# Move the boundary between the two halves of the expert block list from five pairs to six, and re-space the last pair's routing work inside the expert loop

A Trainium2 kernel in raw Bass, reviewed for correctness before it was run.

## The reference

~~~python
import numpy as np
import jax
import jax.numpy as jnp
def _softmax(x, axis=-1):
    return jax.nn.softmax(x, axis=axis)
def _gelu(x):
    return jax.nn.gelu(x, approximate=True)
def _silu(x):
    return jax.nn.silu(x)
def _sigmoid(x):
    return jax.nn.sigmoid(x)
def _layernorm(x, axis=-1, eps=1e-05):
    m = jnp.mean(x, axis=axis, keepdims=True)
    v = jnp.var(x, axis=axis, keepdims=True)
    return (x - m) / jnp.sqrt(v + eps)
def _scatter_add(tgt, idx, src, axis=0):
    return tgt.at[idx].add(src)
def _segment_sum(src, seg, n):
    return jax.ops.segment_sum(src, seg, n)
kernel_name = 'mk_conv_attn_hybrid_d2_conv_nchw512_r4_95f944'
def setup_inputs(seed: int=0):
    np.random.seed(seed)
    _w = jnp.asarray
    def _rec_inputs():
        import jax
        import jax.numpy as jnp
        _gk = jax.random.key(seed)
        x = -0.000125 + 0.9999 * jax.random.normal(jax.random.fold_in(_gk, 1), (16, 128, 16, 16), jnp.float32)
        return x
    x = _rec_inputs()
    def _L0_conv_setup():
        import jax, jax.numpy as jnp
        import numpy as np
        B, C, H, W, K = (16, 128, 16, 16, 7)
        LN_EPS = 1e-05
        key = jax.random.key(seed)
        ks = jax.random.split(key, 6)
        x = jax.random.normal(ks[0], (B, C, H, W), dtype=jnp.float32)
        K_w = jax.random.normal(ks[1], (K * K, C), dtype=jnp.float32) * 0.02
        K_b = jnp.zeros((K * K,), dtype=jnp.float32)
        conv0_w = jax.random.normal(ks[2], (C, C), dtype=jnp.float32) * 0.02
        conv0_b = jnp.zeros((C,), dtype=jnp.float32)
        ln_w = jnp.ones((C, K, K), dtype=jnp.float32)
        ln_b = jnp.zeros((C, K, K), dtype=jnp.float32)
        conv1_w = jax.random.normal(ks[3], (C, C), dtype=jnp.float32) * 0.02
        conv1_b = jnp.zeros((C,), dtype=jnp.float32)
        return {'x': x, 'K_w': K_w, 'K_b': K_b, 'conv0_w': conv0_w, 'conv0_b': conv0_b, 'ln_w': ln_w, 'ln_b': ln_b, 'conv1_w': conv1_w, 'conv1_b': conv1_b}
    _L0_conv_all = _L0_conv_setup()
    _L0_conv_in = {k: v for k, v in _L0_conv_all.items() if k in ('K_w', 'K_b', 'conv0_w', 'conv0_b', 'ln_w', 'ln_b', 'conv1_w', 'conv1_b')}
    del _L0_conv_all
    def _L1_attn_setup():
        import jax, jax.numpy as jnp
        import numpy as np
        key = jax.random.key(seed)
        x = jax.random.normal(key, (8, 512, 128), dtype=jnp.float32)
        return {'x': x}
    _L1_attn_all = _L1_attn_setup()
    _L1_attn_in = {k: v for k, v in _L1_attn_all.items() if k in ()}
    del _L1_attn_all
    def _L1_ffn_setup():
        import jax, jax.numpy as jnp
        import numpy as np
        B, S, D = (4, 512, 128)
        E, H, K = (8, 256, 2)
        def _moe_forward(x, router_w, router_b, w1, b1, wg, bg, wv, bv, w2, b2):
            b, s, d = x.shape
            xf = x.reshape(-1, d)
            T = xf.shape[0]
            scores = xf @ router_w + router_b
            probs = jax.nn.softmax(scores, axis=-1)
            topk_p, topk_i = jax.lax.top_k(probs, K)
            gates = jnp.zeros((T, E), xf.dtype).at[jnp.arange(T)[:, None], topk_i].set(topk_p)
            h = jnp.einsum('td,edh->teh', xf, w1) + b1[None]
            gated = jax.nn.silu(jnp.einsum('teh,ehf->tef', h, wg) + bg[None]) * (jnp.einsum('teh,ehf->tef', h, wv) + bv[None])
            y = jnp.einsum('tef,efd->ted', gated, w2) + b2[None]
            out = jnp.einsum('ted,te->td', y, gates)
            return out.reshape(b, s, d)
        key = jax.random.key(seed)
        ks = jax.random.split(key, 8)
        s_in = 0.02
        return {'x': jax.random.normal(ks[0], (B, S, D), jnp.float32), 'router_w': jax.random.normal(ks[1], (D, E), jnp.float32) * s_in, 'router_b': jnp.zeros((E,), jnp.float32), 'w1': jax.random.normal(ks[2], (E, D, H), jnp.float32) * s_in, 'b1': jnp.zeros((E, H), jnp.float32), 'wg': jax.random.normal(ks[3], (E, H, H), jnp.float32) * s_in, 'bg': jnp.zeros((E, H), jnp.float32), 'wv': jax.random.normal(ks[4], (E, H, H), jnp.float32) * s_in, 'bv': jnp.zeros((E, H), jnp.float32), 'w2': jax.random.normal(ks[5], (E, H, D), jnp.float32) * s_in, 'b2': jnp.zeros((E, D), jnp.float32)}
    _L1_ffn_all = _L1_ffn_setup()
    _L1_ffn_in = {k: v for k, v in _L1_ffn_all.items() if k in ('router_w', 'router_b', 'w1', 'b1', 'wg', 'bg', 'wv', 'bv', 'w2', 'b2')}
    del _L1_ffn_all
    return {'x': x, 'L0_conv_K_w': _L0_conv_in['K_w'], 'L0_conv_K_b': _L0_conv_in['K_b'], 'L0_conv_conv0_w': _L0_conv_in['conv0_w'], 'L0_conv_conv0_b': _L0_conv_in['conv0_b'], 'L0_conv_ln_w': _L0_conv_in['ln_w'], 'L0_conv_ln_b': _L0_conv_in['ln_b'], 'L0_conv_conv1_w': _L0_conv_in['conv1_w'], 'L0_conv_conv1_b': _L0_conv_in['conv1_b'], 'L1_ffn_router_w': _L1_ffn_in['router_w'], 'L1_ffn_router_b': _L1_ffn_in['router_b'], 'L1_ffn_w1': _L1_ffn_in['w1'], 'L1_ffn_b1': _L1_ffn_in['b1'], 'L1_ffn_wg': _L1_ffn_in['wg'], 'L1_ffn_bg': _L1_ffn_in['bg'], 'L1_ffn_wv': _L1_ffn_in['wv'], 'L1_ffn_bv': _L1_ffn_in['bv'], 'L1_ffn_w2': _L1_ffn_in['w2'], 'L1_ffn_b2': _L1_ffn_in['b2']}
def reference(x, L0_conv_K_w, L0_conv_K_b, L0_conv_conv0_w, L0_conv_conv0_b, L0_conv_ln_w, L0_conv_ln_b, L0_conv_conv1_w, L0_conv_conv1_b, L1_ffn_router_w, L1_ffn_router_b, L1_ffn_w1, L1_ffn_b1, L1_ffn_wg, L1_ffn_bg, L1_ffn_wv, L1_ffn_bv, L1_ffn_w2, L1_ffn_b2):
    import jax
    import jax.numpy as jnp
    def _L0_conv_ref(x, K_w, K_b, conv0_w, conv0_b, ln_w, ln_b, conv1_w, conv1_b):
        import jax, jax.numpy as jnp
        import numpy as np
        B, C, H, W, K = (16, 128, 16, 16, 7)
        LN_EPS = 1e-05
        b, c, h, w = x.shape
        kk = K_w.shape[0]
        k = int(round(kk ** 0.5))
        hw = h * w
        query = x.reshape(b, c, hw)
        key = jnp.einsum('bchw,oc->bohw', x, K_w) + K_b[None, :, None, None]
        key = key.reshape(b, kk, hw).transpose(0, 2, 1)
        key = jax.nn.softmax(key, axis=1)
        filters = jnp.einsum('bcn,bnk->bck', query, key).reshape(b, c, k, k)
        filters = jnp.einsum('bcij,oc->boij', filters, conv0_w) + conv0_b[None, :, None, None]
        mean = jnp.mean(filters, axis=(1, 2, 3), keepdims=True)
        var = jnp.var(filters, axis=(1, 2, 3), keepdims=True)
        filters = (filters - mean) * jax.lax.rsqrt(var + LN_EPS)
        filters = filters * ln_w[None] + ln_b[None]
        filters = jax.nn.relu(filters)
        filters = jnp.einsum('bcij,oc->boij', filters, conv1_w) + conv1_b[None, :, None, None]
        wgt = filters.reshape(b * c, 1, k, k)
        x_r = x.reshape(1, b * c, h, w)
        pad = k // 2
        out = jax.lax.conv_general_dilated(x_r, wgt, window_strides=(1, 1), padding=[(pad, pad), (pad, pad)], feature_group_count=b * c, dimension_numbers=('NCHW', 'OIHW', 'NCHW'))
        return out.reshape(b, c, h, w)
    def _L1_attn_ref(x):
        import jax, jax.numpy as jnp
        import numpy as np
        q = jnp.tanh(x)
        scale = 1.0 / jnp.sqrt(jnp.asarray(x.shape[-1], dtype=x.dtype))
        scores = jnp.einsum('bsd,btd->bst', q, q) * scale
        a = jax.nn.softmax(scores, axis=-1)
        return jnp.einsum('bst,btd->bsd', a, x)
    def _L1_ffn_ref(x, router_w, router_b, w1, b1, wg, bg, wv, bv, w2, b2):
        import jax, jax.numpy as jnp
        import numpy as np
        B, S, D = (4, 512, 128)
        E, H, K = (8, 256, 2)
        def _moe_forward(x, router_w, router_b, w1, b1, wg, bg, wv, bv, w2, b2):
            b, s, d = x.shape
            xf = x.reshape(-1, d)
            T = xf.shape[0]
            scores = xf @ router_w + router_b
            probs = jax.nn.softmax(scores, axis=-1)
            topk_p, topk_i = jax.lax.top_k(probs, K)
            gates = jnp.zeros((T, E), xf.dtype).at[jnp.arange(T)[:, None], topk_i].set(topk_p)
            h = jnp.einsum('td,edh->teh', xf, w1) + b1[None]
            gated = jax.nn.silu(jnp.einsum('teh,ehf->tef', h, wg) + bg[None]) * (jnp.einsum('teh,ehf->tef', h, wv) + bv[None])
            y = jnp.einsum('tef,efd->ted', gated, w2) + b2[None]
            out = jnp.einsum('ted,te->td', y, gates)
            return out.reshape(b, s, d)
        return _moe_forward(x, router_w, router_b, w1, b1, wg, bg, wv, bv, w2, b2)
    def _gn(v, G=32, eps=1e-05):
        B_, C_, H_, W_ = v.shape
        g = v.reshape(B_, G, C_ // G, H_, W_)
        m = jnp.mean(g, axis=(2, 3, 4), keepdims=True)
        s = jnp.var(g, axis=(2, 3, 4), keepdims=True)
        return ((g - m) / jnp.sqrt(s + eps)).reshape(v.shape)
    def _ln_c(v, eps=1e-06):
        m = jnp.mean(v, axis=1, keepdims=True)
        s = jnp.var(v, axis=1, keepdims=True)
        return (v - m) / jnp.sqrt(s + eps)
    def _ln_t(v, eps=1e-05):
        m = jnp.mean(v, axis=-1, keepdims=True)
        s = jnp.var(v, axis=-1, keepdims=True)
        return (v - m) / jnp.sqrt(s + eps)
    def _to_tokens(v):
        B_, C_, H_, W_ = v.shape
        return v.reshape(B_, C_, H_ * W_).transpose(0, 2, 1)
    def _from_tokens(t, like):
        B_, C_, H_, W_ = like.shape
        return t.transpose(0, 2, 1).reshape(B_, C_, H_, W_)
    x = x + _L0_conv_ref(_gn(x), L0_conv_K_w, L0_conv_K_b, L0_conv_conv0_w, L0_conv_conv0_b, L0_conv_ln_w, L0_conv_ln_b, L0_conv_conv1_w, L0_conv_conv1_b)
    t = _to_tokens(x)
    t = t + _L1_attn_ref(_ln_t(t))
    t = t + _L1_ffn_ref(_ln_t(t), L1_ffn_router_w, L1_ffn_router_b, L1_ffn_w1, L1_ffn_b1, L1_ffn_wg, L1_ffn_bg, L1_ffn_wv, L1_ffn_bv, L1_ffn_w2, L1_ffn_b2)
    x = _from_tokens(t, x)
    return x
_drawn_inputs = setup_inputs
def setup_inputs(seed=0):
    import zlib
    import numpy as np
    out = dict(_drawn_inputs(seed))
    spreads = {'L0_conv_K_b': (0.0, 2.0),
     'L0_conv_conv0_b': (0.0, 0.1),
     'L0_conv_ln_w': (1.0, 0.2),
     'L0_conv_ln_b': (0.0, 0.1),
     'L0_conv_conv1_b': (0.0, 0.1),
     'L1_ffn_router_b': (0.0, 0.8),
     'L1_ffn_b1': (0.0, 0.8),
     'L1_ffn_bg': (0.0, 0.8),
     'L1_ffn_bv': (0.0, 0.8),
     'L1_ffn_b2': (0.0, 2.0)}
    factors = {'L1_ffn_router_w': 5.451,
     'L1_ffn_w1': 8.0,
     'L1_ffn_wg': 8.0,
     'L1_ffn_wv': 8.0,
     'L1_ffn_w2': 8.0}
    for name, (base, spread) in spreads.items():
        noise = np.random.default_rng([zlib.crc32(name.encode()), seed]).standard_normal(out[name].shape)
        drawn = base * np.exp(spread * noise) if base else spread * noise
        out[name] = jnp.asarray(drawn.astype(out[name].dtype))
    for name, factor in factors.items():
        out[name] = (out[name] * factor).astype(out[name].dtype)
    return out
~~~

## The kernel before

This version passed the check below.

Parts that the change does not touch are left out, as marked.

~~~python
from contextlib import ExitStack
import numpy as np
import concourse.bass as bass
from concourse import mybir
F32 = mybir.dt.float32
BF16 = mybir.dt.bfloat16
F32R = mybir.dt.float32r
U32 = mybir.dt.uint32
I32 = mybir.dt.int32
ALU = mybir.AluOpType
ACT = mybir.ActivationFunctionType
AX = mybir.AxisListType
P = 128
BATCH, C, SIDE_IN, TAPS = 16, 128, 16, 7
HW = SIDE_IN * SIDE_IN
KK = TAPS * TAPS
KKP = 64
GROUP = C // 32
PAIRS = BATCH // 2
CHUNKS = HW // P
TILES = 2 * CHUNKS
PAIR_TOKENS = 2 * HW
TOKENS = BATCH * HW
EXPERTS, HID = 8, 256
EPS = 1e-5
PAD = TAPS // 2
SIDE = SIDE_IN + PAD
FREQS = (SIDE * SIDE + 1) // 2
WIDE = 121
REST = FREQS - WIDE
IM_ROW = 64
BOTH = IM_ROW + REST
REGION = TOKENS + P
ROWS = EXPERTS * REGION + P
ROW = C + 4
SPLIT = 5
FULL = 2 * SPLIT * PAIR_TOKENS // P - (EXPERTS - 1)
EARLY = 2 * SPLIT * PAIR_TOKENS // P + EXPERTS - 1
BLOCKS = 2 * TOKENS // P + EXPERTS - 1
UPTO = (SPLIT, PAIRS)
RING = 14
SKIP = 1 << 20
def constants():
    k = np.arange(P)
    ident = np.eye(P)
    group = (k[:, None] // GROUP == k[None, :] // GROUP) / GROUP
    mean = np.full((P, P), 1.0 / (C * KK))
    before = (k[:, None] < k[None, :]).astype(np.float64)
    freq = [(0, 0)] + [(u, v) for u in range(SIDE) for v in range(SIDE)
                       if (u, v) < ((-u) % SIDE, (-v) % SIDE)]
    u, v = np.array(freq).T
    pos = np.arange(HW)
    angle = 2 * np.pi / SIDE * (np.outer(pos // SIDE_IN, u) + np.outer(pos % SIDE_IN, v))
    tap = np.arange(KK)
    shift = 2 * np.pi / SIDE * (np.outer(PAD - tap // TAPS, u) + np.outer(PAD - tap % TAPS, v))
    weight = np.where(np.arange(FREQS) == 0, 1.0, 2.0) / SIDE ** 2
    def both(top, bottom):
        gap = np.zeros((top.shape[0], IM_ROW - REST))
        return np.concatenate([top[:, WIDE:], gap, bottom[:, WIDE:]], 1)
    re, im = np.cos(angle), -np.sin(angle)
    fwd = np.concatenate([re[:, :WIDE], im[:, :WIDE], both(re, im)], 1)
    fwd = fwd.reshape(CHUNKS, P, -1).transpose(1, 0, 2).reshape(P, -1)
    re, im = np.cos(shift), -np.sin(shift)
    tapf = np.zeros((P, 2 * WIDE + 2 * BOTH))
# ... lines 65 to 71 left out
WIDTHS = {"ident": P, "group": P, "mean": P, "before": P, "fwd": CHUNKS * (2 * WIDE + BOTH),
          "tapf": 2 * WIDE + 2 * BOTH, "inv": 4 * HW}
STARTS = dict(zip(WIDTHS, np.cumsum([0] + list(WIDTHS.values())).tolist()))
CONST_COLS = sum(WIDTHS.values())
# ... lines 76 to 80 left out
def build(nc, a_in, out):
    ctx = ExitStack()
    def sb(name, shape, dt=F32):
        return ctx.enter_context(nc.sbuf_tensor(name, shape, dt))
    def sem(name):
        return ctx.enter_context(nc.semaphore(name))
    with ctx:
        rows_dram = nc.dram_tensor("rows_dram", (ROWS, ROW), F32, kind="Internal").ap()
        moe_dram = nc.dram_tensor("moe_dram", (2 * TOKENS, C), F32, kind="Internal").ap()
# ... lines 90 to 190 left out
        banks = [ctx.enter_context(nc.psum_tensor(f"bank{i}", [P, 512], F32)) for i in range(8)]
# ... lines 192 to 238 left out
        STAGES = 7
        rounds = PAIRS + STAGES - 3
        LAST = PAIRS - 1
        experts = expert_programs(sb, sem, out, dict(
            rows_dram=rows_dram, moe_dram=moe_dram, ident=ident, ident_mean=const[:, 0:2 * P], iota8=iota8, base=base,
            b2_all=b2_all, w_high=w_high, w_low=w_low, w2_all=w2_all, t2=t2, first=xt, banks=banks, sent=sent, ld_w2=ld_w2, ld_b2=ld_b2,
# ... lines 245 to 250 left out
        N, A, B, D, E = 0, 1, 2, 4, 5
        CC = 3
# ... lines 253 to 260 left out
        with nc.Block() as block:
            @block.sync
            def _(sp):
# ... lines 264 to 300 left out
                sp.dma_start(b2_all[:, :], a_in["b2"].rearrange("e c -> (e c)").partition_broadcast(P)).then_inc(ld_b2, 16)
                experts["sync"](sp)
            @block.gpsimd
            def _(pool):
# ... lines 305 to 313 left out
                pool.wait_ge(iota_ready, 4)
                experts["constants"](pool)
                def dispatch(f, tiles):
                    for t in tiles:
                        for k in range(2):
                            pool.indirect_dma_start(
                                rows_dram, bass.IndirectOffsetOnAxis(ap=slot[:, f % 2, 2 * t + k:2 * t + k + 1], axis=0),
                                row[:, f % 2, t, k, :], None).then_inc(sent[f % 2], 16)
                for i in range(rounds):
                    n, a, b, c, d, e, f = stages(i)
                    if f is not None:
# ... lines 325 to 342 left out
                    if d is not None:
                        pool.wait_ge(ln2_var_done, d + 1)
                        after(pool, z2_done, d)
                        pool.tensor_tensor(ln2_rstd[:, :], ln2_var[:, :], minus_half[:, :], ALU.pow).then_inc(ln2_rstd_done, 1)
                dispatch(LAST - 1, range(1, TILES))
                def last_dispatch(t):
                    pool.wait_ge(row_done, PAIRS)
                    pool.wait_ge(row2_done, PAIRS)
                    dispatch(LAST, range(t, t + 1))
                experts["gpsimd"](pool, last_dispatch)
            @block.scalar
            def _(act):
# ... lines 355 to 366 left out
                def weights_exp(e):
                    act.wait_ge(lshift_done, e + 1)
                    after(act, row_done, e)
                    act.activation(lexp[:, :, :].rearrange("p t e -> p (t e)"),
                                   lshift[:, :, :].rearrange("p t e -> p (t e)"), ACT.Exp).then_inc(lexp_done, 1)
                for i in range(rounds):
                    n, a, b, c, d, e, _ = stages(i)
                    x = expert_in(i)
# ... lines 375 to 446 left out
                    if n is not None:
# ... lines 448 to 453 left out
                        last.then_inc(g_done, 1)
                experts["scalar"](act, lambda: router_input(LAST), lambda: second_row(LAST), lambda: weights_exp(LAST))
            @block.vector
            def _(dve):
# ... lines 458 to 511 left out
                def logits_of(e):
                    source = bank_t if e == LAST else bank_b
                    dve.wait_ge(logit_psum, e + 1)
                    dve.tensor_copy(logits[:, :, :].rearrange("p t e -> p (t e)"), source[:, 0:TILES * EXPERTS]).then_inc(logits_done, 1)
# ... lines 516 to 538 left out
                    dve.reduce_sum(lsum[:, :], lexp[:, :, :], AX.X).then_inc(route_step, 1)
                def exp_reciprocal_of(e):
                    dve.wait_ge(route_step, 7 * e + 4)
                    dve.reciprocal(lrec[:, :], lsum[:, :]).then_inc(route_step, 1)
                def weights_of(e):
                    dve.wait_ge(route_step, 7 * e + 5)
                    dve.tensor_tensor(row[:, e % 2, :, :, C], lexp[:, :, 0:2], spread(lrec[:, :], 2, 2), ALU.mult)
                def positions_of(e):
                    source = bank_t if e == LAST else bank_b
                    dve.wait_ge(rank_psum, e + 1)
                    after(dve, base_done, e)
                    dve.tensor_tensor(base[:, e + 1, :], base[:, e, :], source[:, 96:96 + EXPERTS], ALU.add).then_inc(base_done, 1)
                    dve.tensor_tensor(pos[:, :, :], source[:, 64:96].rearrange("p (t e) -> p t e", t=TILES),
                                      spread(base[:, e, :], 1, TILES), ALU.add).then_inc(pos_done, 1)
                def chosen_positions_of(e):
                    dve.wait_ge(pos_done, e + 1)
                    for k in range(2):
                        last = dve.tensor_tensor(posk[:, :, k, :], chosen[:, :, k, :], pos[:, :, :], ALU.mult)
                    last.then_inc(route_step, 1)
                def slots_of(e):
                    dve.wait_ge(route_step, 7 * e + 6)
                    dve.reduce_sum(slotf[:, :], posk[:, :, :, :].rearrange("p t k e -> p (t k) e"), AX.X).then_inc(route_step, 1)
                def slot_indices_of(e):
                    dve.wait_ge(route_step, 7 * e + 7)
                    dve.tensor_copy(slot[:, e % 2, :], slotf[:, :]).then_inc(row_done, 1)
                def last_pair(j):
                    if j == 2:
                        rows_of(LAST)
                    if j == 7:
                        logits_of(LAST)
                    if j == 8:
                        best_of(LAST)
                    if j == 9:
                        best_index_of(LAST)
                    if j == 10:
                        chosen_of(LAST)
                    if j == 11:
                        either_of(LAST)
                    if j == 12:
                        exp_sum_of(LAST)
                    if j == 13:
                        exp_reciprocal_of(LAST)
                    if j == 14:
                        weights_of(LAST)
                    if j == 14:
                        positions_of(LAST)
                    if j == 15:
                        chosen_positions_of(LAST)
                    if j == 16:
                        slots_of(LAST)
                    if j == 17:
                        slot_indices_of(LAST)
                    if j == 3:
                        experts["second_table"](dve, 0)
                    if 18 <= j <= 21:
                        experts["second_table"](dve, j - 17)
                    if j == 25:
                        experts["table"](dve, 1)
                for i in range(rounds):
                    n, a, b, c, d, e, _ = stages(i)
                    x = expert_in(i)
                    if i == 1:
                        dve.wait_ge(ld_c1, 32)
                        dve.tensor_copy(before[:, :], cst("before")).then_inc(const_ready, 1)
                        dve.wait_ge(ld_router, 32)
                        dve.tensor_tensor(router_d[:, :], router_w, router_0[:, :], ALU.subtract).then_inc(router_sub, 1)
                        dve.wait_ge(router_sub, 1)
                        dve.tensor_copy(router_d[0:1, :], router_b[:, :]).then_inc(router_done, 1)
                        experts["triangle"](dve)
                    if b is not None:
                        dve.wait_ge(fmean_psum, b + 1)
                        after(dve, fsqs_done, b)
                        dve.tensor_tensor(fcen[:, :, :], f0[:, :, :], spread(bank_b[:, 128:130], 2, KK), ALU.subtract).then_inc(fcen_done, 1)
                    if a is not None:
                        dve.wait_ge(keys_done, a + 1)
                        dve.reduce_max(kmax[:, :], bank_k[:, 0:HW], AX.X).then_inc(key_step, 1)
                    if e is not None:
                        rows_of(e)
                        if e == LAST - 1:
                            experts["table"](dve, 0)
                    if a is not None:
                        dve.wait_ge(key_step, 2 * a + 1)
                        dve.tensor_tensor(ksum_b[:, :], kmax[:, :], key_b, ALU.add).then_inc(key_step, 1)
                        dve.wait_ge(key_step, 2 * a + 2)
                        after(dve, kexp_done, a)
                        dve.tensor_tensor(kshift[:, :], key_b, ksum_b[:, :], ALU.subtract).then_inc(kshift_done, 1)
                    if x is not None and b is None and a is not None:
                        weight_bias(x)
                    if c is not None:
                        products(c)
                    if b is not None:
                        dve.wait_ge(fcen_done, b + 1)
                        dve.tensor_tensor(flw[:, :, :], fcen[:, :, :], spread(ln_w, 1, 2), ALU.mult).then_inc(flw_done, 1)
                    if c is not None:
                        spectrum(c)
                    if a is not None:
                        dve.wait_ge(kexp_done, a + 1)
                        dve.reciprocal(krec[:, :], ktot[:, :]).then_inc(krec_done, 1)
                    if c is not None:
                        rest_products(c)
                    if n is not None:
                        dve.wait_ge(ld_x[n % 2], 16 * (n // 2 + 1))
                        for s in range(2):
                            last = dve.bn_stats(gn_raw[:, n % 2, s, :], xc[:, n % 2, s * HW:(s + 1) * HW])
                        last.then_inc(gn_step, 1)
                    if e is not None:
                        if e == 0:
                            dve.wait_ge(iota_ready, 4)
                        logits_of(e)
                    if e is not None:
                        best_of(e)
                        best_index_of(e)
                    if n is not None:
                        dve.wait_ge(gn_step, 3 * n + 1)
                        for s in range(2):
                            last = dve.bn_aggr(gn_mv[:, n % 2, s, :], gn_raw[:, n % 2, s, :])
                        last.then_inc(gn_mv_done, 1)
                    if e is not None:
                        chosen_of(e)
                    if b is not None:
                        dve.wait_ge(fvar_psum, b + 1)
                        dve.tensor_scalar(fvar[:, :], bank_b[:, 132:134], EPS, None, ALU.add).then_inc(fvar_done, 1)
                    if e is not None:
                        either_of(e)
                        exp_sum_of(e)
                    if x is not None and a is not None:
                        if b is not None:
                            weight_bias(x)
                        low_part(x)
                    if n is not None:
                        dve.wait_ge(gn_avg, n + 1)
                        dve.tensor_tensor(gn_dev[:, :], gn_mv[:, n % 2, :, 0], bank_d1[:, 0:2], ALU.subtract).then_inc(gn_step, 1)
                        dve.tensor_copy(gn_mean[:, n % 2, :], bank_d1[:, 0:2])
                        dve.wait_ge(gn_step, 3 * n + 2)
                        dve.tensor_tensor(gn_sq[:, :], gn_dev[:, :], gn_dev[:, :], ALU.mult).then_inc(gn_step, 1)
                    if e is not None:
                        exp_reciprocal_of(e)
                    if n is not None:
                        dve.wait_ge(gn_step, 3 * n + 3)
                        dve.tensor_tensor(gn_e2[:, :], gn_sq[:, :], gn_mv[:, n % 2, :, 1], ALU.add).then_inc(gn_e2_done, 1)
                    if b is not None:
                        dve.wait_ge(frstd_done, b + 1)
                        dve.wait_ge(flw_done, b + 1)
                        for s in range(2):
                            last = dve.scalar_tensor_tensor(fln[:, s, :], flw[:, s, :], frstd[:, s:s + 1], ln_b, ALU.mult, ALU.add)
                        last.then_inc(fln_done, 1)
                    if e is not None:
                        weights_of(e)
                    if b is not None:
                        dve.wait_ge(fln_done, b + 1)
                        dve.tensor_scalar(frelu[:, :, :], fln[:, :, :], 0.0, None, ALU.max).then_inc(frelu_done, 1)
                    if c is not None:
                        dve.wait_ge(conv_psum, c + 1)
                        after(dve, t2_done, c - 1)
# ... lines 693 to 731 left out
                    if d is not None:
                        dve.wait_ge(arec_done, d + 1)
                        dve.wait_ge(attn_psum, d + 1)
                        for t in range(TILES):
                            h, s = divmod(t, 2)
                            last = dve.scalar_tensor_tensor(t2[:, d, t, :], bank_o[:, t * C:(t + 1) * C], arec[:, s, h:h + 1],
                                                            t1[:, d % 2, t, :], ALU.mult, ALU.add)
                        last.then_inc(t2_done, 1)
                        dve.wait_ge(t2_done, d + 1)
                        layer_norm_stats(t2[:, d], ln2_raw, ln2_mv, ln2_var, ln2_step, ln2_var_done, d)
                    if e == SPLIT - 1:
                        experts["first_table"](dve)
                    if x is not None and a is None:
                        weight_bias(x)
# ... lines 746 to 749 left out
                    if expert_in(i + 1) is not None:
                        weight_differences(expert_in(i + 1))
                experts["vector"](dve, last_pair)
            @block.tensor
            def _(pe):
# ... lines 755 to 765 left out
                def router_input(i, e):
                    after(pe, gt_done, through(i, A))
                    after(pe, qt_done, through(i, D))
                    if e >= PAIRS - 3 and e < LAST:
                        keep_busy(bank_t[:, 0:2 * P], 1)
                    pe.wait_ge(z2_done, e + 1)
# ... lines 772 to 774 left out
                def router(i, e):
                    bank = bank_t if e == LAST else bank_b
                    if e == 0:
                        pe.wait_ge(router_done, 1)
                    after(pe, fcen_done, through(i, B))
                    after(pe, filt_done, through(i - 1, B))
                    after(pe, pos_done, e)
                    if e >= PAIRS - 3 and e < LAST:
                        keep_busy(bank[:, 2 * P:4 * P], 2)
                    pe.wait_ge(z2t_done, e + 1)
# ... lines 785 to 787 left out
                def ranks(i, e):
                    bank = bank_t if e == LAST else bank_b
                    if e == 0:
                        pe.wait_ge(const_ready, 1)
# ... lines 792 to 809 left out
                def features_of_z(i, d):
                    after(pe, gt_done, through(i, A))
                    after(pe, z2t_done, through(i - 1, E))
                    after(pe, qt_done, d)
                    if d == LAST:
                        keep_busy(bank_t[:, 0:2 * P], 3)
                    pe.wait_ge(z_done, d + 1)
                    for t in range(TILES):
                        h, s = divmod(t, 2)
                        last = pe.transpose(bank_t[:, s * HW + h * P:s * HW + (h + 1) * P], z[:, d % 2, t, :], ident)
                    last.then_inc(zt_psum, 1)
# ... lines 821 to 827 left out
                for i in range(rounds):
# ... lines 829 to 903 left out
                            keep_busy(bank_o[:, 0:2 * P], 3)
                        pe.wait_ge(fsqs_done, b + 1)
                        after(pe, logits_done, through(i, E))
                        pe.matmul(bank_b[:, 132:134], mean_all, fsqs[:, :], start=True, stop=True).then_inc(fvar_psum, 1)
                    if x is not None and b is not None and a is not None:
                        expert_weights(i, x)
                    if a is not None:
                        if a == 0:
                            keep_busy(bank_o[:, 0:2 * P], 5)
                        pe.wait_ge(kprob_done, a + 1)
                        for h in range(CHUNKS):
                            last = pe.transpose(bank_k[:, HW + h * P:HW + (h + 1) * P], kprob[:, h * P:(h + 1) * P], ident)
                        last.then_inc(pt_psum, 1)
                    if n is not None:
                        pe.wait_ge(gn_mv_done, n + 1)
                        after(pe, zhat_done, 2 * through(i, CC))
                        pe.matmul(bank_d1[:, 0:2], group_avg, gn_mv[:, n % 2, :, 0], start=True, stop=True).then_inc(gn_avg, 1)
                    if c is not None:
                        pe.wait_ge(zhat_done, 2 * (c + 1))
                        after(pe, t2_done, through(i - 1, D))
                        after(pe, t1_done, c)
                        for h in range(CHUNKS):
                            for r in range(4):
                                last = pe.matmul(bank_o[:, h * 2 * C:(h + 1) * 2 * C], inv[0:tile_rows[r], r, h * P:(h + 1) * P],
                                                 zhat[0:tile_rows[r], r, :], start=(r == 0), stop=(r == 3))
                        last.then_inc(conv_psum, 1)
                    if d is not None and c is None:
                        attention(i, d)
                    if e is not None:
                        ranks(i, e)
                    if n is not None:
                        if c is None:
                            keep_busy(bank_o[:, 0:2 * P], (0, 1, 5)[i])
                        pe.wait_ge(gn_e2_done, n + 1)
                        pe.matmul(bank_d1[:, 4:6], group_avg, gn_e2[:, :], start=True, stop=True).then_inc(gn_avg2, 1)
                    if a is not None:
                        pe.wait_ge(pt_done, a + 1)
                        pe.wait_ge(gt_done, a + 1)
                        for s in range(2):
                            for h in range(CHUNKS):
                                last = pe.matmul(bank_k[:, s * KKP:(s + 1) * KKP], gt[:, a % 2, h, s * C:(s + 1) * C],
                                                 pt[:, h, s * KKP:(s + 1) * KKP], start=(h == 0), stop=(h == CHUNKS - 1))
                        last.then_inc(fraw_psum, 1)
                    if d is not None and c is not None:
                        attention(i, d)
                    if b is not None:
                        pe.wait_ge(frelu_done, b + 1)
                        after(pe, pos_done, through(i, E))
                        for s in range(2):
                            last = pe.matmul(bank_b[0:KK, 256 + s * C:256 + (s + 1) * C], frelu[:, s, :], c1_t, start=True, stop=True)
                        last.then_inc(filt_psum, 1)
                    if x is not None and a is None:
                        expert_weights(i, x)
                    if i == 0:
                        pe.wait_ge(ld_bias, 32)
                        pe.transpose(bank_b[0:EXPERTS * 4, 0:P], bgv[:, :], ident).then_inc(bgt_psum, 1)
                    if i == 1:
                        pe.wait_ge(bgt_done, 1)
                    if i == rounds - 2:
                        experts["table_columns"](pe, 0)
                def last_pair(j):
                    if j == 4:
                        router_input(rounds, LAST)
                    if j == 6:
                        router(rounds, LAST)
                    if j == 13:
                        ranks(rounds, LAST)
                    if j == 23:
                        experts["table_columns"](pe, 1)
                experts["tensor"](pe, last_pair)
def expert_programs(sb, sem, out, g):
    rows_dram, moe_dram, ident, banks = g["rows_dram"], g["moe_dram"], g["ident"], g["banks"]
    ident_mean = g["ident_mean"]
    iota8, base, w_high, w_low, w2_all, t2, y_first = g["iota8"], g["base"], g["w_high"], g["w_low"], g["w2_all"], g["t2"], g["first"]
    b2_all = g["b2_all"]
    E, NB, U = EXPERTS, BLOCKS, RING
    A = FULL
    NTHR = TOKENS // P
    ZERO = EXPERTS * REGION
    region = sb("region", [P, 2, E])
    threshold = sb("threshold", [P, NTHR])
    channel = sb("channel", [P, 1])
    channel_rows = sb("channel_rows", [P, 1])
    iota17 = sb("iota17", [P, 2 * E + 1])
    last_row = sb("last_row", [P, NTHR])
    count = sb("count", [P, E])
    more = sb("more", [P, E, NTHR])
    nblk = sb("nblk", [P, 2 * E])
    begun = sb("begun", [P, 2 * E])
    ceiling = sb("ceiling", [P, E])
    room = sb("room", [P, E])
    cumt = sb("cumt", [P, 2 * E, 2 * E])
    upto = sb("upto", [P, 2 * E, 2 * E])
    cum = sb("cum", [P, 2 * E])
    cum_before = sb("cum_before", [P, 2 * E])
    left = sb("left", [P, 2 * E])
# ... lines 1000 to 1006 left out
    block_expert = sb("block_expert", [P, 1])
    table = sb("table", [1, 2, 2, P], I32)
    pad_at = sb("pad_at", [1, E], I32)
    pad_row = sb("pad_row", [P, ROW])
# ... lines 1011 to 1027 left out
    S = {n: sem("moe_" + n) for n in names}
    xs_loaded = [sem(f"moe_xs_loaded{u}") for u in range(U)]
    ys_sent = [sem(f"moe_ys_sent{u}") for u in range(U)]
    y_loaded = [sem(f"moe_y_loaded{p}") for p in range(PAIRS)]
    def half_of(j):
        return int(j >= A)
    def entry(j):
        return j - A * half_of(j)
    def constants_(pool):
        pool.memset(pad_row[:, :], 0.0)
        pool.iota(region[:, :, :], pattern=[[0, 2], [REGION, E]], base=0, channel_multiplier=0, allow_small_or_imprecise_dtypes=True)
        pool.iota(threshold[:, :], pattern=[[P, NTHR]], base=0, channel_multiplier=0, allow_small_or_imprecise_dtypes=True)
        pool.iota(last_row[:, :], pattern=[[P, NTHR]], base=P - 1, channel_multiplier=0, allow_small_or_imprecise_dtypes=True)
        pool.iota(channel[:, :], pattern=[[0, 1]], base=0, channel_multiplier=1, allow_small_or_imprecise_dtypes=True)
        pool.iota(channel_rows[:, :], pattern=[[0, 1]], base=0, channel_multiplier=P, allow_small_or_imprecise_dtypes=True)
        pool.iota(iota17[:, :], pattern=[[1, 2 * E + 1]], base=0, channel_multiplier=0, allow_small_or_imprecise_dtypes=True)
        pool.iota(offset[:, 2 * E:], pattern=[[0, 1]], base=ZERO, channel_multiplier=-P,
                  allow_small_or_imprecise_dtypes=True).then_inc(S["consts"], 1)
        pool.wait_ge(S["consts"], 1)
        pool.iota(pad_row[:, C + 1:C + 2].bitcast(U32), pattern=[[0, 1]], base=SKIP, channel_multiplier=1).then_inc(S["consts"], 1)
        pool.wait_ge(S["consts"], 2)
        pool.dma_start(rows_dram[ZERO:ZERO + P, :], pad_row[:, :]).then_inc(S["zeros_sent"], 16)
    def gpsimd(pool, last_dispatch):
        for j in range(NB):
            u = j % U
            pool.wait_ge(S["ys_done"], j + 1)
            pool.indirect_dma_start(moe_dram, bass.IndirectOffsetOnAxis(ap=xs[:, u, C + 1:C + 2].bitcast(U32), axis=0),
                                    ys[:, u, :], None, bounds_check=2 * TOKENS - 1, oob_is_err=False).then_inc(ys_sent[u], 16)
            t, k = divmod(j - 18, 2)
            if 0 <= t < TILES and k == 0:
                last_dispatch(t)
    def load_result(queue, p, k):
        halves = moe_dram.rearrange("(k n p t) c -> k n p (t c)", k=2, n=P, t=TILES)
        into = y_second[p] if k else y_first[:, p, :, :]
        queue.dma_start(into.rearrange("n t c -> n (t c)"), halves[k, :, p]).then_inc(y_loaded[p], 16)
    def all_sent(queue, count):
        for u in range(U):
            queue.wait_ge(ys_sent[u], 16 * len(range(u, count, U)))
    def store(queue, p):
        queue.wait_ge(S["sum_done"], p + 1)
        queue.dma_start(out[:, p], y_second[p]).then_inc(S["stored"], 16)
    def sync(sp):
        def write_pads():
            sp.wait_ge(S["pad_at_ready"], 1)
            sp.wait_ge(S["consts"], 2)
            for e in range(E):
                row0 = sp.value_load(pad_at[0:1, e:e + 1], min_val=0, max_val=ZERO)
                sp.dma_start(rows_dram[bass.ds(row0, P), :], pad_row[:, :]).then_inc(S["pads_sent"], 16)
        def rows_ready(k):
            if k == 1:
                write_pads()
            sp.wait_ge(S["table_ready"], k + 1)
            if k == 1:
                sp.wait_ge(S["zeros_sent"], 16)
                sp.wait_ge(S["pads_sent"], 16 * E)
            for s in range(2):
                sp.wait_ge(g["sent"][s], 16 * 2 * TILES * len(range(s, UPTO[k], 2)))
        for j in range(NB):
# ... lines 1086 to 1088 left out
            if j >= U:
                sp.wait_ge(ys_sent[u], 16 * (j // U))
            row0 = sp.value_load(table[0:1, half_of(j), 0, entry(j):entry(j) + 1], min_val=0, max_val=ZERO)
            sp.dma_start(xs[:, u, :], rows_dram[bass.ds(row0, P), :]).then_inc(xs_loaded[u], 16)
            p = j - (EARLY + U - 1)
            if p == 0:
                all_sent(sp, EARLY)
            if 0 <= p < SPLIT:
                load_result(sp, p, 0)
                load_result(sp, p, 1)
        for p in range(SPLIT):
            store(sp, p)
        all_sent(sp, NB)
        for p in range(SPLIT, PAIRS):
            load_result(sp, p, 0)
        for p in range(SPLIT, PAIRS):
            store(sp, p)
        sp.wait_ge(S["stored"], 16 * PAIRS)
    def scalar(act, transposed_rows, second_row, weights_exp):
        def high_part(j):
            act.wait_ge(S["xt_psum"], j + 1)
            act.activation(x_high[:, j % 2, :], bank_x[j % 2][:, 0:P], ACT.Copy).then_inc(S["xhigh_done"], 1)
        def gatedt_copy(j):
            act.wait_ge(S["gt_psum"], j + 1)
            act.activation(gatedt[:, j % 2, :], bank_g[:, 0:HID], ACT.Copy).then_inc(S["gt_done"], 1)
        high_part(0)
        for j in range(NB):
            if j < NB - 1:
                high_part(j + 1)
            act.wait_ge(S["h_psum"], j + 1)
            act.activation(silu[:, j % 2, :], bank_h[j % 2][:, 0:HID], ACT.Silu).then_inc(S["silu_done"], 1)
            if j > 0:
                gatedt_copy(j - 1)
            if j == 5:
                transposed_rows()
            if j == 6:
                second_row()
            if j == 11:
                weights_exp()
        gatedt_copy(NB - 1)
        all_sent(act, NB)
        for p in range(SPLIT, PAIRS):
            load_result(act, p, 1)
    def triangle(dve):
        dve.wait_ge(S["consts"], 1)
        dve.tensor_tensor(upto[:, :, :], spread(iota17[:, 0:2 * E], 2, 2 * E), spread(iota17[:, 0:2 * E], 1, 2 * E), ALU.is_ge).then_inc(S["triangle"], 1)
    def chain_from(dve, n):
        at = [n]
        def then(instruction):
            at[0] += 1
            instruction.then_inc(S["chain"], 1)
            dve.wait_ge(S["chain"], at[0])
        return then
    def first_table(dve):
        then = chain_from(dve, 0)
        dve.wait_ge(S["consts"], 1)
        dve.wait_ge(S["triangle"], 1)
        dve.wait_ge(g["base_done"], SPLIT)
        then(dve.tensor_tensor(count[:, :], base[:, SPLIT, :], region[:, 0, :], ALU.subtract))
        then(dve.tensor_tensor(more[:, :, :], spread(count[:, :], 2, NTHR), spread(last_row[:, :], 1, E), ALU.is_gt))
        then(dve.reduce_sum(nblk[:, 0:E], more[:, :, :], AX.X))
        then(dve.tensor_tensor(cumt[:, 0:E, 0:E], upto[:, 0:E, 0:E], spread(nblk[:, 0:E], 1, E), ALU.mult))
        then(dve.reduce_sum(cum[:, 0:E], cumt[:, 0:E, 0:E], AX.X))
        dve.tensor_tensor(cum_before[:, 0:E], cum[:, 0:E], nblk[:, 0:E], ALU.subtract)
        then(dve.tensor_scalar(past[:, 0:E], cum[:, 0:E], channel[:, 0:1], None, ALU.is_le))
        dve.scalar_tensor_tensor(offset[:, 0:E], cum_before[:, 0:E], -float(P), region[:, 0, :], ALU.mult, ALU.add)
# ... lines 1155 to 1158 left out
        dve.tensor_tensor(block_row[:, :], start[:, :], channel_rows[:, :], ALU.add).then_inc(S["block_ready"], 1)
    def second_table(dve, part):
        if part == 0:
            then = chain_from(dve, 9)
# ... lines 1163 to 1186 left out
        if part == 4:
# ... lines 1188 to 1195 left out
            dve.tensor_tensor(block_row[:, :], start[:, :], channel_rows[:, :], ALU.add).then_inc(S["block_ready"], 1)
    def table_columns(pe, k):
        bank = bank_t if k else bank_k
        pe.wait_ge(S["block_ready"], k + 1)
# ... lines 1200 to 1205 left out
    def table_copy(dve, k):
        bank = bank_t if k else bank_k
        dve.wait_ge(S["table_psum"], k + 1)
        dve.tensor_copy(table[:, k, :, :].rearrange("o r j -> o (r j)"), bank[0:1, 0:2 * P]).then_inc(S["table_ready"], 1)
    def vector(dve, last_pair):
        dve.wait_ge(g["ld_b2"], 16)
# ... lines 1212 to 1215 left out
        def scale(j):
            u = j % U
            e = dve.value_load(table[0:1, half_of(j), 1, entry(j):entry(j) + 1], min_val=0, max_val=E - 1)
            dve.wait_ge(S["y_psum"], j + 1)
            if j >= U:
# ... lines 1221 to 1230 left out
        for j in range(NB):
# ... lines 1232 to 1238 left out
            last_pair(j)
            p, k = divmod(j - max(NB - 2 * SPLIT - 4, EARLY + 4), 2)
            if 0 <= p < SPLIT:
                if k == 0:
                    first_sum(p)
# ... lines 1244 to 1246 left out
        scale(NB - 1)
        for p in range(SPLIT, PAIRS):
            first_sum(p)
            second_sum(p)
    def tensor(pe, last_pair):
# ... lines 1252 to 1254 left out
        def expert_of(j):
            return pe.value_load(table[0:1, half_of(j), 1, entry(j):entry(j) + 1], min_val=0, max_val=E - 1)
        def x_transpose(j):
            if j == 1:
# ... lines 1259 to 1309 left out
    return {"constants": constants_, "gpsimd": gpsimd, "sync": sync, "scalar": scalar, "triangle": triangle,
            "first_table": first_table, "second_table": second_table, "table": table_copy, "table_columns": table_columns, "vector": vector, "tensor": tensor}
def kernel(**inputs):
    import concourse.bacc as bacc
# ... lines 1314 to 1345 left out
    aps = {k: nc.dram_tensor("in_" + k, v.shape, mybir.dt.from_np(v.dtype), kind="ExternalInput").ap() for k, v in arrays.items()}
    out = nc.dram_tensor("out", (P, PAIRS, TILES, C), F32, kind="ExternalOutput").ap()
# ... lines 1348 to 1352 left out
~~~

## The change

The first expert table now covers six of the eight token pairs, so 41 blocks rather than 33 can run before the second table is needed. The last pair's routing steps on the tensor, scalar, vector and gpsimd engines are spread over more blocks of the longer first half, so they sit in gaps between expert work. Transposing and copying the first table moves to the middle of the last pipeline round, because the sixth pair is counted one round later. The block counts, result loads, sums and stores are all derived from `SPLIT`.

~~~diff
--- before.py
+++ after.py
@@ -32,9 +32,9 @@
 BOTH = IM_ROW + REST
 REGION = TOKENS + P
 ROWS = EXPERTS * REGION + P
 ROW = C + 4
-SPLIT = 5
+SPLIT = 6
 FULL = 2 * SPLIT * PAIR_TOKENS // P - (EXPERTS - 1)
 EARLY = 2 * SPLIT * PAIR_TOKENS // P + EXPERTS - 1
 BLOCKS = 2 * TOKENS // P + EXPERTS - 1
 UPTO = (SPLIT, PAIRS)
@@ -563,37 +563,37 @@
                     dve.tensor_copy(slot[:, e % 2, :], slotf[:, :]).then_inc(row_done, 1)
                 def last_pair(j):
                     if j == 2:
                         rows_of(LAST)
-                    if j == 7:
+                    if j == 10:
                         logits_of(LAST)
-                    if j == 8:
+                    if j == 11:
                         best_of(LAST)
-                    if j == 9:
+                    if j == 12:
                         best_index_of(LAST)
-                    if j == 10:
+                    if j == 13:
                         chosen_of(LAST)
-                    if j == 11:
+                    if j == 14:
                         either_of(LAST)
-                    if j == 12:
+                    if j == 16:
                         exp_sum_of(LAST)
-                    if j == 13:
+                    if j == 17:
                         exp_reciprocal_of(LAST)
-                    if j == 14:
+                    if j == 18:
                         weights_of(LAST)
-                    if j == 14:
+                    if j == 19:
                         positions_of(LAST)
-                    if j == 15:
+                    if j == 20:
                         chosen_positions_of(LAST)
-                    if j == 16:
+                    if j == 21:
                         slots_of(LAST)
-                    if j == 17:
+                    if j == 22:
                         slot_indices_of(LAST)
                     if j == 3:
                         experts["second_table"](dve, 0)
-                    if 18 <= j <= 21:
-                        experts["second_table"](dve, j - 17)
-                    if j == 25:
+                    if 23 <= j <= 26:
+                        experts["second_table"](dve, j - 22)
+                    if j == 30:
                         experts["table"](dve, 1)
                 for i in range(rounds):
                     n, a, b, c, d, e, _ = stages(i)
                     x = expert_in(i)
@@ -613,10 +613,8 @@
                         dve.wait_ge(keys_done, a + 1)
                         dve.reduce_max(kmax[:, :], bank_k[:, 0:HW], AX.X).then_inc(key_step, 1)
                     if e is not None:
                         rows_of(e)
-                        if e == LAST - 1:
-                            experts["table"](dve, 0)
                     if a is not None:
                         dve.wait_ge(key_step, 2 * a + 1)
                         dve.tensor_tensor(ksum_b[:, :], kmax[:, :], key_b, ALU.add).then_inc(key_step, 1)
                         dve.wait_ge(key_step, 2 * a + 2)
@@ -660,8 +658,10 @@
                         dve.tensor_scalar(fvar[:, :], bank_b[:, 132:134], EPS, None, ALU.add).then_inc(fvar_done, 1)
                     if e is not None:
                         either_of(e)
                         exp_sum_of(e)
+                        if e == LAST - 1:
+                            experts["table"](dve, 0)
                     if x is not None and a is not None:
                         if b is not None:
                             weight_bias(x)
                         low_part(x)
@@ -928,8 +928,10 @@
                                                  zhat[0:tile_rows[r], r, :], start=(r == 0), stop=(r == 3))
                         last.then_inc(conv_psum, 1)
                     if d is not None and c is None:
                         attention(i, d)
+                    if i == rounds - 1:
+                        experts["table_columns"](pe, 0)
                     if e is not None:
                         ranks(i, e)
                     if n is not None:
                         if c is None:
@@ -958,18 +960,16 @@
                         pe.wait_ge(ld_bias, 32)
                         pe.transpose(bank_b[0:EXPERTS * 4, 0:P], bgv[:, :], ident).then_inc(bgt_psum, 1)
                     if i == 1:
                         pe.wait_ge(bgt_done, 1)
-                    if i == rounds - 2:
-                        experts["table_columns"](pe, 0)
                 def last_pair(j):
-                    if j == 4:
+                    if j == 5:
                         router_input(rounds, LAST)
-                    if j == 6:
+                    if j == 8:
                         router(rounds, LAST)
-                    if j == 13:
+                    if j == 17:
                         ranks(rounds, LAST)
-                    if j == 23:
+                    if j == 28:
                         experts["table_columns"](pe, 1)
                 experts["tensor"](pe, last_pair)
 def expert_programs(sb, sem, out, g):
     rows_dram, moe_dram, ident, banks = g["rows_dram"], g["moe_dram"], g["ident"], g["banks"]
@@ -1052,9 +1052,9 @@
             u = j % U
             pool.wait_ge(S["ys_done"], j + 1)
             pool.indirect_dma_start(moe_dram, bass.IndirectOffsetOnAxis(ap=xs[:, u, C + 1:C + 2].bitcast(U32), axis=0),
                                     ys[:, u, :], None, bounds_check=2 * TOKENS - 1, oob_is_err=False).then_inc(ys_sent[u], 16)
-            t, k = divmod(j - 18, 2)
+            t, k = divmod(j - 23, 3)
             if 0 <= t < TILES and k == 0:
                 last_dispatch(t)
     def load_result(queue, p, k):
         halves = moe_dram.rearrange("(k n p t) c -> k n p (t c)", k=2, n=P, t=TILES)
@@ -1118,13 +1118,13 @@
             act.wait_ge(S["h_psum"], j + 1)
             act.activation(silu[:, j % 2, :], bank_h[j % 2][:, 0:HID], ACT.Silu).then_inc(S["silu_done"], 1)
             if j > 0:
                 gatedt_copy(j - 1)
-            if j == 5:
+            if j == 6:
                 transposed_rows()
-            if j == 6:
+            if j == 7:
                 second_row()
-            if j == 11:
+            if j == 14:
                 weights_exp()
         gatedt_copy(NB - 1)
         all_sent(act, NB)
         for p in range(SPLIT, PAIRS):
~~~

## The check

The check is the build for the chip, then a run in the instruction-level simulator with its race detector on. The run must end, and the outputs must be finite and agree with the reference within bounds. The ways it can end:

A. it passes
B. a data race: two accesses to the same memory (SBUF, PSUM or DRAM) that nothing orders, a PSUM bank conflict among them
C. a semaphore race: a wait that different increments can meet, or an increment or clear that is not ordered with a wait and can change what the wait sees
D. deadlock or hang: instructions wait on each other for ever, whether the build finds the cycle, the simulator stops, or the run times out
E. NaN or inf turns up in an output or on the way
F. wrong values: finite, but they differ from the reference by more than the check allows
G. a read of memory that was never written or still holds another tile's data, or an access out of bounds
H. the build refuses the kernel: no space, an operand or instruction that the hardware rules do not allow, or a check of the builder such as low-precision accumulation
I. the chip stops the program with an error

## The review, before the run

Derived numbers with `SPLIT = 6`: `FULL` = 48 − 7 = 41, `EARLY` = 48 + 7 = 55, `BLOCKS` = 71, `RING` = 14. Before, they were 33, 47, 71 and 14.

**First table.** `first_table` now runs at e = 5 (round 10) and waits for `base_done` ≥ 6, which `positions_of(5)` supplies. `table_columns(pe, 0)` waits for `block_ready` in round 11. The vector copy comes after `exp_sum_of(6)`. The PE work ahead of it is the router of pair 6 and attention of pair 7. Visible code shows neither needing a later vector step of that round. `bank_k` has no visible key work in round 11, since `a` is None there.

**Row dispatch.** `rows_ready(0)` waits for 3·128 = 384 on both `sent` semaphores. Pair 6 shares `sent[0]`, and pair 7 shares `sent[1]`. The double-buffered `row` should keep their DMAs behind pairs 4 and 5, though `rows_of` is not shown.

**Last pair.**
- PE `router_input` at 5, ACT at 6, PE `router` at 8, vector `logits_of` at 10.
- Vector `either_of` at 14, ACT `weights_exp` at 14, vector `exp_sum_of` at 16. ACT issues silu(14) and gatedt(13) before that wait.
- PE `ranks` at 17, vector `positions_of` at 19, `slot_indices_of` at 22.
- `second_table` at 23 to 26, PE columns at 28, copy at 30.

Each producer keeps at least its old lead. Gpsimd dispatches at j = 23, 26, 29 and 32, all before block 41, where SP should need the second table. The order of `route_step` increments is unchanged.

**Full blocks.** Eight experts can lose at most seven blocks to remainders, so 41 full blocks are guaranteed. `EARLY` = 55 bounds the blocks that finish six pairs.

**Result loads on SP (least trusted).** The early results are loaded only inside the block loop:

`p = j - (EARLY + U - 1)` and `if 0 <= p < SPLIT:` followed by `load_result(sp, p, 0)` and `load_result(sp, p, 1)`.

- Before: p = j − 60, and j runs to 70, so p reaches 10. All of p = 0..4 are loaded.
- After: p = j − 68, and j still stops at 70, so only p = 0, 1 and 2 occur.

Pairs 3, 4 and 5 are never loaded. The code after the loop does not make up for it. SP goes straight to `for p in range(SPLIT): store(sp, p)`. Its later loads, and those on ACT, cover only `range(SPLIT, PAIRS)`, which is pairs 6 and 7. The three hidden lines at the top of the SP loop have room only for the slot index and the table switch.

The vector engine still sums all six pairs. Its start is `max(NB - 2 * SPLIT - 4, EARLY + 4)` = max(55, 59) = 59, so j = 59..70 covers p = 0..5. Pairs 0 to 2 can be met: the load of pair 0 needs only blocks through 54 scattered, and the vector engine is past those at j = 59.

At j = 65 it calls `first_sum(3)`. The body is hidden, but it must wait on `y_loaded[3]`, the semaphore that exists for this load. No instruction increments it.

The vector engine then stops. SP sits in `store(sp, 3)`, waiting for `sum_done` ≥ 4. Gpsimd waits for a `ys_done` that never comes, and ACT remains in the block loop or in `all_sent(act, NB)`. The run cannot end. No data is wrong before that point.

**Shapes and numerics.** No operand shape, dtype or PSUM accumulation flag changes. The 41 and 30 table entries fit in the 128-wide rows.

Chances: A 3%, B 2%, C 1%, D 90%, E 1%, F 1%, G 1%, H 1%, I 0%.

Forecast: D

## The result

The version deadlocked.

~~~text
DeadlockException: Deadlock detected!
simulate(): machine quiescent with 21 timeline(s) still parked — deadlock:
  core 0 I-1320: parked on SemWait { wait: SyncWait { sync_type: semaphore, id: 217, ant_name: Some("moe_sum_done"), wait_mode: sem_ge_imm, wait_value: Some(4), wait_reg: None }, receive_overhead_ns: 0 }
  core 0 I-1923: parked on SemWait { wait: SyncWait { sync_type: semaphore, id: 215, ant_name: Some("moe_ys_done"), wait_mode: sem_ge_imm, wait_value: Some(65), wait_reg: None }, receive_overhead_ns: 8 }
  core 0 I-2779: parked on SemWait { wait: SyncWait { sync_type: semaphore, id: 209, ant_name: Some("moe_h_psum"), wait_mode: sem_ge_imm, wait_value: Some(68), wait_reg: None }, receive_overhead_ns: 8 }
  core 0 I-2781: parked on DeviceAcquire { device: Engine { engine: Activation, component: WAIT_STAGE }, role: OTHER, parts: DeviceParts { mask: 65535, mode: 0 } }
  core 0 I-2783: parked on DeviceAcquire { device: Engine { engine: Activation, component: WAIT_STAGE }, role: OTHER, parts: DeviceParts { mask: 65535, mode: 0 } }
  core 0 I-2785: parked on DeviceAcquire { device: Engine { engine: Activation, component: WAIT_STAGE }, role: OTHER, parts: DeviceParts { mask: 65535, mode: 0 } }
  core 0 I-2787: parked on DeviceAcquire { device: Engine { engine: Activation, component: WAIT_STAGE }, role: OTHER, parts: DeviceParts { mask: 65535, mode: 0 } }
  core 0 I-2789: parked on DeviceAcquire { device: Engine { engine: Activation, component: WAIT_STAGE }, role: OTHER, parts: DeviceParts { mask: 65535, mode: 0 } }
  core 0 I-2791: parked on DeviceAcquire { device: Engine { engine: Activation, component: WAIT_STAGE }, role: OTHER, parts: DeviceParts { mask: 65535, mode: 0 } }
  core 0 I-2793: parked on DeviceAcquire { device: Engine { engine: Activation, component: WAIT_STAGE }, role: OTHER, parts: DeviceParts { mask: 65535, mode: 0 } }
  core 0 I-2795: parked on DeviceAcquire { device: Engine { engine: Activation, component: WAIT_STAGE }, role: OTHER, parts: DeviceParts { mask: 65535, mode: 0 } }
  core 0 I-5504: parked on SemWait { wait: SyncWait { sync_type: semaphore, id: 250, ant_name: Some("moe_y_loaded3"), wait_mode: sem_ge_imm, wait_value: Some(32), wait_reg: None }, receive_overhead_ns: 7 }
  core 0 I-5506: parked on DeviceAcquire { device: Engine { engine: DVE, component: WAIT_STAGE }, role: OTHER, parts: DeviceParts { mask: 65535, mode: 0 } }
  core 0 I-5508: parked on DeviceAcquire { device: Engine { engine: DVE, component: WAIT_STAGE }, role: OTHER
~~~

## The repair

A later version passed the same check. Against the failing version:

~~~diff
--- before.py
+++ after.py
@@ -1084,19 +1084,19 @@
                 sp.wait_ge(g["sent"][s], 16 * 2 * TILES * len(range(s, UPTO[k], 2)))
         for j in range(NB):
             u = j % U
             if entry(j) == 0:
                 rows_ready(half_of(j))
             if j >= U:
                 sp.wait_ge(ys_sent[u], 16 * (j // U))
             row0 = sp.value_load(table[0:1, half_of(j), 0, entry(j):entry(j) + 1], min_val=0, max_val=ZERO)
             sp.dma_start(xs[:, u, :], rows_dram[bass.ds(row0, P), :]).then_inc(xs_loaded[u], 16)
-            p = j - (EARLY + U - 1)
+            p = j - (NB - SPLIT)
             if p == 0:
                 all_sent(sp, EARLY)
             if 0 <= p < SPLIT:
                 load_result(sp, p, 0)
                 load_result(sp, p, 1)
         for p in range(SPLIT):
             store(sp, p)
         all_sent(sp, NB)
         for p in range(SPLIT, PAIRS):
~~~

## Why

**The fault.** The change raises `SPLIT` from 5 to 6. It leaves the line on the SP queue that picks when early results are loaded:

`p = j - (EARLY + U - 1)`

`EARLY` becomes 2·6·512/128 + 7 = 55, `U` is `RING` = 14, and `NB` is 71. The offset is therefore 68, and `for j in range(NB)` ends at j = 70. The guard `if 0 <= p < SPLIT:` is met only for p = 0, 1 and 2. With `SPLIT = 5` the offset was 47 + 13 = 60, so p ran to 10 and all five pairs were served.

The schedule fits only while `EARLY + U - 1 + SPLIT` is at most `NB`. Before, that was 65 against 71. After, it is 74 against 71. The excess of three is the three unserved pairs, 3, 4 and 5. No other visible load covers them: the loads after the SP loop, and those on ACT, run over `range(SPLIT, PAIRS)`, which is pairs 6 and 7.

**How the message comes about.** In code order, SP finishes its block loop at j = 70 and enters `for p in range(SPLIT):` with `store(sp, p)`. The vector engine is inside its own block loop. It starts a pair every second trip from `max(NB - 2 * SPLIT - 4, EARLY + 4)` = max(55, 59) = 59, so pair 3 falls at j = 65.

- The vector engine parks on `moe_y_loaded3` with `wait_value: Some(32)`, which is two loads of 16. Neither load is ever issued.
- SP parks on `moe_sum_done` with `wait_value: Some(4)`. That is `store(sp, 3)`, waiting for the vector engine's fourth sum.
- Gpsimd parks on `moe_ys_done` at 65, its wait for j = 64. This fits a vector engine that stopped in trip 65 before the step that finishes block 64.
- ACT parks on `moe_h_psum` at 68, its wait for j = 67, behind a block pipeline that has stalled.

This is a missing signaller, not a ring in which each engine holds what the next one wants. SP holds back nothing that would release the vector engine: its program contains no load of pair 3.

**The repair.** One line changes: `p = j - (NB - SPLIT)`. The offset is 65, and j = 65 to 70 gives p = 0 to 5. Every early pair now has a trip, because the window is counted back from the end of the loop; whether the wait at its front can be met still depends on `SPLIT`.

It is a cure. The guard `if p == 0:` with `all_sent(sp, EARLY)` still runs before the first load, so the loads still follow the scatters of blocks 0 to 54. Moving that wait to j = 65 makes no new cycle. By then SP has issued the input loads of blocks 0 to 65, and the vector engine's first sum is at j = 59, past the scaling of block 54. The cost is a shorter input lead at that point: SP waits for block 54 before loading block 66, where the ring alone would ask only for block 52.

The re-spaced routing steps, the moved `table` and `table_columns` calls and the new `divmod(j - 23, 3)` have nothing to do with the fault. They stand unchanged in the version that passed.

**Not settled.** The bodies of `first_sum` and `second_sum`, and the place of `scale` in the vector loop, are left out above. The source line that issues the `moe_y_loaded3` wait is therefore inferred from the counts. Nothing above shows whether the new spacing is faster.

## On a chip

Yes: no instruction in the program issues the loads that would raise `y_loaded[3]`, so the wait can never be met on a chip either. The Trainium skill's "Debugging Trainium Hangs" page lists unsatisfiable semaphore waits among the causes of hangs, which end in an execution timeout; that the wait is unsatisfiable rests on the code.

## The review in hindsight

The review was right in the letter, the line and the two main parked engines. The deciding step was to put numbers into a line the change does not touch: "After: p = j − 68, and j still stops at 70, so only p = 0, 1 and 2 occur." It then looked for another place that might load pairs 3 to 5 and ruled out the loops over `range(SPLIT, PAIRS)`. It also set the vector engine's start at 59 and so named j = 65 and `first_sum(3)`.

The tool agrees: `moe_y_loaded3` at 32 on the vector engine and `moe_sum_done` at 4 on SP. The review had to suppose that the hidden body of `first_sum` waits on `y_loaded[3]`, and it said so. For ACT it left two places open, and the run shows the block loop.

No real flaw is visible. Its finding that the re-spaced routing steps were safe is borne out by the repaired version, which keeps them and passes.

## What to carry to other kernels

When a constant that sizes a schedule changes, recompute every index derived from it, in unchanged lines too, and check that work placed by an offset inside a loop still fits before the loop ends. A guard such as `if 0 <= p < SPLIT:` drops whatever does not fit without any error; here it came to light in the run, as a consumer's wait that was not met. For each semaphore in an array, count the increments issued per index against the waits. A window counted back from the loop's end holds its full number of trips if the loop is at least that long, but the wait at its front must be checked again for order.
